# A change to a kernel

A Trainium2 kernel in raw Bass. Each change is traced through the code before it is run; then its result is given, and at the end why.

## The kernel

This version passes the check below. Parts that the changes do not touch are left out, as marked.

~~~python
from contextlib import ExitStack
import numpy as np
import concourse.bass as bass
from concourse import mybir
ALU = mybir.AluOpType
ACT = mybir.ActivationFunctionType
F32 = mybir.dt.float32
F16 = mybir.dt.float16
BF16 = mybir.dt.bfloat16
I32 = mybir.dt.int32
U16 = mybir.dt.uint16
P = 128
C = 512
S = 64
SIDE = 8
J = C // P
NQ = 4
GC = 16
GROUPS = C // GC
SL = GC * S
FU = NQ * SL
UNIT = NQ * (P // GROUPS)
BANK = 512
PAIRS = GC // 2
HEAD = TAIL = 4
SLOTS = 4
EPS = 1e-5
ST = 6
TAPS = 9
CG = 32
IMG = 16
PACK = 1024.0
WORD = 64.0
OFFSET = float(CG * TAPS)
ROOT = 32.0
BATCH = 4
HELPED = 3
PARTS = 4 * NQ - HELPED
RANKS = 6 * 2 * NQ
SIGNS = ['++++----', '+++--+--', '+-+++--+', '+--++-+-', '+-+-++-+', '++---+++', '+++-+-+-', '++-++-++']
def clifford_terms():
    bits = [0, 1, 2, 4, 3, 5, 6, 7]
    table = np.zeros((8, 8, 8), np.float32)
    for k in range(8):
        for q in range(8):
            table[k, bits.index(bits[k] ^ bits[q]), q] = 1.0 if SIGNS[k][q] == "+" else -1.0
    return table
def two_layer_kernel(nc, x, w0, b0, conv_w, g1, be1, g2, be2, prelu_a, ident_in, quarter_in, clif_in, pick_in, route_in, out):
    N = x.shape[0]
    B = N // UNIT
    T2 = (B // 2) * J
# ... lines 52 to 54 left out
    ob = out.rearrange("(u n m) (g c) h w -> u (m g) n (c h w)", n=NQ, m=4, g=GROUPS)
    y_dram = nc.dram_tensor("y_scratch", [B // 4, 4 * P * FU], F32).ap()
    h_dram = nc.dram_tensor("h_scratch", [B // 4, 2 * P * FU], I32).ap()
    y_unit = y_dram.rearrange("b (p c u f) -> b u p c f", p=P, c=GC, u=4)
    y_four = y_dram.rearrange("b (p q f) -> b q p f", p=P, q=4)
    h_four = h_dram.rearrange("b (p q f) -> b q p f", p=P, q=4)
    y_chan = y_dram.rearrange("b (v m k c f) -> (b v) k c m f", v=2, m=2, k=J, c=P)
    h_chan = h_dram.rearrange("b (v m k c f) -> (b v) k c m f", v=2, m=2, k=J, c=P)
    with ExitStack() as ctx:
        def sb(name, shape, dt=F32):
            return ctx.enter_context(nc.sbuf_tensor(name, shape, dt))
        def sem(name):
            return ctx.enter_context(nc.semaphore(name))
        ring_x = sb("ring_x", [P, SLOTS, FU])
        ring_y = sb("ring_y", [P, 2, FU])
        low = sb("low", [P, 2 * FU + 2 * SLOTS * SL])
        late = sb("late", [P, 2, 2048])
        early = sb("early", [P, GC * P])
        gn = sb("gn", [P, B, 2, NQ])
# ... lines 74 to 128 left out
        bn2_q = sb("bn2_q", [P, GC, 2])
# ... lines 130 to 132 left out
        gnb = sb("gnb", [P, 3, 4, 2, NQ])
# ... lines 134 to 142 left out
        frame = late_16[:, J * TAPS * P:J * TAPS * P + 2 * IMG * S].rearrange("p (k f) -> p k f", k=2)
        prep_y = ring_y[:, :, :].rearrange("p s f -> p (s f)")
        cw = prep_y[:, 0:J * CG * TAPS].rearrange("p (k f) -> p k f", k=J)
        cw_cent = prep_y[:, 2048:2048 + J * CG * TAPS].rearrange("p (k f) -> p k f", k=J)
        cw_sign = prep_y[:, 4096:4096 + J * TAPS * P // 2].bitcast(BF16).rearrange("p (k t f) -> p k t f", k=J, t=TAPS)
        clif = prep_y[0:S, 6912:6912 + 8 * P].rearrange("p (k f) -> p k f", k=8)
        psT = ctx.enter_context(nc.psum_tensor("psT", [P, 2, SL], F32))
        psV = ctx.enter_context(nc.psum_tensor("psV", [P, 2, SL], F32))
        h_acc = [psT[:, 0, :], psT[:, 1, :], psV[:, 0, :], psV[:, 1, :]]
        def y2_slot(s):
            return ring_x[:, s // 2, 2048 * (s % 2):2048 * (s % 2) + 2048]
        def word_slot(s):
            return ring_x[:, 2, 1024 * s:1024 * s + 1024].bitcast(I32)
        def sign_slot(s):
            return ring_x[:, 3, 1024 * s:1024 * s + 1024].bitcast(F16)
        def sign_half(s, e):
            return sign_slot(s).rearrange("p (r e f) -> p e r f", e=2, f=NQ * SIDE)[:, e]
        def y3_slot(s):
            slot = ring_y[:, s, :] if s < 2 else low[:, 0:FU]
            return slot.rearrange("p (c d e n f) -> p c d e n f", c=4, d=2, e=2, n=NQ)
        def h3_slot(s):
            slot = low[:, 3 * FU + 2048 * s:3 * FU + 2048 * (s + 1)] if s < 2 else late[:, 1, :]
            return slot.bitcast(I32)
        def out_slot(s):
            slot = ring_x[:, 2 * s:2 * s + 2, :].rearrange("p s f -> p (s f)") if s < 2 else low[:, FU:3 * FU]
            return slot.rearrange("p (e d n f) -> p e d n f", e=2, d=2, n=NQ)
        def relu_slot(m):
            return late[:, 0, SL * (m % 2):SL * (m % 2 + 1)]
        const_loaded = sem("const_loaded")
        cleared = sem("cleared")
# ... lines 173 to 199 left out
        u_small = sem("u_small")
        y_done = sem("y_done")
        y_last = sem("y_last")
        y_stored = [sem(f"y_stored{s}") for s in range(2)]
        cell = sem("cell")
        pivoted = sem("pivoted")
        bn1_step = sem("bn1_step")
# ... lines 207 to 210 left out
        bn1_routed = sem("bn1_routed")
        y2_loaded = [sem(f"y2_loaded{s}") for s in range(SLOTS)]
        signed = sem("signed")
        packed = sem("packed")
        conv_done = sem("conv_done")
# ... lines 216 to 219 left out
        h_stored = [sem(f"h_stored{s}") for s in range(SLOTS)]
# ... lines 221 to 225 left out
        y3_loaded = [sem(f"y3_loaded{s}") for s in range(3)]
        h3_loaded = [sem(f"h3_loaded{s}") for s in range(3)]
        bn2_scaled = sem("bn2_scaled")
        gn_copied = sem("gn_copied")
        affine_done = sem("affine_done")
        relu_done = sem("relu_done")
        x1_rebuilt = sem("x1_rebuilt")
        x1_helped = sem("x1_helped")
# ... lines 234 to 236 left out
        added = sem("added")
        out_stored = [sem(f"out_stored{s}") for s in range(3)]
        def rounds(eng, body, total, head=HEAD):
            loops = (total - head - TAIL) // SLOTS
            for c in range(head):
                body(0, c)
            with eng.Fori(0, loops) as i:
                for c in range(head, head + SLOTS):
                    body(i, c)
            for c in range(head, head + TAIL):
                body(loops, c)
        def from_round(i, c, n):
            return not (isinstance(i, int) and SLOTS * i + c < n)
        def until(i, c, n):
            return not (isinstance(i, int) and SLOTS * i + c >= n)
        def row(ap, b):
            if isinstance(b, int):
                return ap[b]
            one = ap[bass.ds(b, 1)]
            return one.rearrange("a p f -> (a p) f") if len(one.shape) == 3 else one.rearrange(
                "a p n f -> (a p) n f")
        N_CONST = 16
        SCALES = 8
        CELLS = 8
# ... lines 261 to 263 left out
        def _(sp):
            def load_x(i, c):
                s = c % SLOTS
                sp.dma_start(ring_x[:, s, :].rearrange("p (n f) -> p n f", n=NQ), row(xb, SLOTS * i + c)).then_inc(
                    x_loaded[s], 16)
            load_x(0, 0)
# ... lines 270 to 285 left out
            def store_y(i, c):
                b = SLOTS * i + c
                sp.wait_ge(y_done, 4 * b + 4)
                sp.dma_start(row(y_unit[:, c % SLOTS], i + c // SLOTS), ring_y[:, c % 2, :].rearrange("p (c f) -> p c f", c=GC)).then_inc(
                    y_stored[c % 2], 16)
            def pass1(i, c):
                b = SLOTS * i + c
                if until(i, c, B - 3):
                    if from_round(i, c, 1):
                        sp.wait_ge(evicted, 4 * b)
                    load_x(i, c + 3)
                if from_round(i, c, 2):
                    store_y(i, c - 2)
            rounds(sp, pass1, B)
            def load_y2(i, c):
                s = c % SLOTS
                sp.dma_start(y2_slot(s).rearrange("p (m f) -> p m f", m=2),
                             row(y_chan[:, c % J], i + c // J)).then_inc(y2_loaded[s], 16)
            sp.wait_ge(evicted, 4 * (B - 2))
            sp.wait_ge(y_stored[0], 32)
            sp.wait_ge(y_stored[1], 32)
            for c in range(SLOTS):
                load_y2(0, c)
            loops1 = (B - SLOTS) // SLOTS
            store_y(loops1, SLOTS - 2)
            sp.wait_ge(y_last, NQ)
            sp.dma_start(y_unit[B // 4 - 1, SLOTS - 1], ring_y[:, 1, :].rearrange("p (c f) -> p c f", c=GC)).then_inc(y_stored[1], 16)
            for s in range(2):
                sp.wait_ge(y_stored[s], 16 * (B // 2))
            def store_h(i, c):
                t = SLOTS * i + c
                sp.wait_ge(unpacked, t + 1)
                sp.dma_start(row(h_chan[:, c % J], i + c // J),
                             word_slot(c % SLOTS).rearrange("p (m f) -> p m f", m=2)).then_inc(h_stored[c % SLOTS], 16)
            def pass2(i, c):
                t = SLOTS * i + c
                if until(i, c, T2 - SLOTS):
                    sp.wait_ge(signed, t + 1)
                    load_y2(i, c + SLOTS)
                if from_round(i, c, 3):
                    store_h(i, c - 3)
            rounds(sp, pass2, T2, 2 * HEAD)
            def load_y3(t):
                sp.dma_start(y3_slot(t % 3).rearrange("p c d e n f -> p (c d e n f)"),
                             y_four[t // 4, t % 4]).then_inc(y3_loaded[t % 3], 16)
            def load_h3(t):
                sp.dma_start(h3_slot(t % 3), h_four[t // 4, t % 4]).then_inc(h3_loaded[t % 3], 16)
            for s in range(SLOTS):
                sp.wait_ge(h_stored[s], 32)
            loops2 = (T2 - SLOTS) // SLOTS
            for c in range(1, SLOTS):
                store_h(loops2, c)
                load_y3(c - 1)
                if c < 3:
                    load_h3(c - 1)
            load_h3(2)
            for s in range(SLOTS):
                sp.wait_ge(h_stored[s], 16 * (T2 // SLOTS))
            def store_out(pair, e):
                for d in range(2):
                    sp.dma_start(ob[4 * (pair // 2) + 2 * d + e][:, :, 512 * (pair % 2):512 * (pair % 2) + 512],
                                 out_slot(pair % 3)[:, e, d]).then_inc(out_stored[pair % 3], 16)
            def pass3(t):
                if t >= 2:
                    sp.wait_ge(added, 4 * (t // 2 * 2))
                    store_out(t // 2 - 1, t % 2)
                if t + 3 < T3:
                    sp.wait_ge(affine_done, 4 * t + 4)
                    load_h3(t + 3)
                    sp.wait_ge(x1_rebuilt, PARTS * (t + 1))
                    load_y3(t + 3)
            for t in range(T3):
                pass3(t)
            sp.wait_ge(added, 4 * T3)
            for e in range(2):
                store_out(T3 // 2 - 1, e)
            for s in range(3):
                sp.wait_ge(out_stored[s], 64 * ((T3 // 2 + 2 - s) // 3))
        @block.gpsimd
        def _(pool):
# ... lines 366 to 389 left out
                pool.tensor_tensor(split[:, k, 5, :], rest[:, 1, :], unit_ones[:, :], ALU.mult).then_inc(x_scaled, 1)
            def normalise_z(i, c, j):
                b, s = SLOTS * i + c, c % SLOTS
                if j == 0:
                    pool.wait_ge(u_small, b + 1)
                    if from_round(i, c, 2):
                        pool.wait_ge(y_stored[c % 2], 16 * (2 * i + c // 2))
                    pool.sem_inc(y_begun)
                pool.tensor_scalar(
                    ring_y[:, c % 2, :].rearrange("p (r n s) -> p n r s", r=GC, n=NQ)[:, j],
                    ring_z[:, c % 2, SL * j:SL * (j + 1)].rearrange("p (r s) -> p r s", r=GC),
                    u_r[:, s, j:j + 1], u_nm[:, s, j:j + 1], ALU.mult, ALU.add).then_inc(y_done, 1)
            def u_scale(i, c):
                b, s = SLOTS * i + c, c % SLOTS
                kept = gn[:, b, :, :] if isinstance(b, int) else gn[:, bass.ds(b, 1), :, :].rearrange(
                    "p a m n -> p (a m) n")
                pool.wait_ge(z_agged, 4 * b + 4)
                pool.tensor_tensor(u_ve[:, c % 2, :], z_agg[:, s, :, 1], eps[:, :], ALU.add).then_inc(u_ve_done, 1)
                pool.tensor_scalar(u_neg[:, c % 2, :], z_agg[:, s, :, 0], -1.0, None, ALU.mult).then_inc(u_ve_done, 1)
                pool.tensor_copy(kept[:, 0, :], z_agg[:, s, :, 0])
                pool.wait_ge(u_ve_done, 2 * b + 1)
                pool.tensor_tensor(u_r[:, s, :], u_ve[:, c % 2, :], minus_half[:, 0:NQ], ALU.pow).then_inc(u_r_done, 1)
                pool.wait_ge(u_r_done, b + 1)
                pool.wait_ge(u_ve_done, 2 * b + 2)
                pool.tensor_tensor(u_nm[:, s, :], u_neg[:, c % 2, :], u_r[:, s, :], ALU.mult)
                pool.tensor_tensor(u_r2[:, s, :], u_r[:, s, :], u_r[:, s, :], ALU.mult)
                pool.tensor_tensor(kept[:, 1, :], u_ve[:, c % 2, :], u_r[:, s, :], ALU.mult).then_inc(u_small, 1)
            def wide(ap):
                return ap.unsqueeze(2).to_broadcast([P, NQ, GC])
# ... lines 419 to 442 left out
            def pass1(i, c):
                if until(i, c, B - 1):
                    x_scale(i, c + 1)
                if from_round(i, c, 2):
                    cells(i, c - 2)
                if from_round(i, c, 1):
                    u_scale(i, c - 1)
                    for j in range(NQ):
                        normalise_z(i, c - 1, j)
# ... lines 452 to 464 left out
        def _(act):
            act.wait_ge(const_loaded, 16 * N_CONST)
            act.wait_ge(cleared, 1)
            for g in range(P // CG):
                rows = slice(CG * g, CG * g + CG)
                act.activation(cw_sign[rows, :, :, rows],
                               cw[rows, :, :].rearrange("p k (i t) -> p k t i", t=TAPS), ACT.Sign).then_inc(cw_signed, 1)
            act.wait_ge(w_centred, J)
            for k in range(J):
                act.activation(cw_cent[:, k, :], cw_cent[:, k, :], ACT.Abs,
                               accum_out=wabs[:, k:k + 1]).then_inc(w_abs_done, 1)
            def copy_turned(i, c, n):
                step = 4 * (SLOTS * i + c) + n
                act.wait_ge(turned, step + 1)
                if from_round(i, c, 1) or n >= SLOTS:
                    act.wait_ge(mixed, step - 3)
                act.activation(ring_gT[:, n % SLOTS, :], psT[:, n % 2, :], ACT.Copy).then_inc(gT_done, 1)
            def x_mean(i, c, j):
                s = c % SLOTS
                if j == 0:
                    act.wait_ge(x_loaded[s], 16 * (i + c // SLOTS + 1))
                act.activation(ring_g[:, 2 * (j % 2), :], ring_x[:, s, SL * j:SL * (j + 1)], ACT.Copy,
                               scale=-1.0 / (SL * ROOT), accum_out=x_ms[:, s, 0, j:j + 1]).then_inc(x_meaned, 1)
            def x_square(i, c, j):
                s = c % SLOTS
                act.wait_ge(x_meaned, 4 * (SLOTS * i + c) + j + 1)
                act.activation(ring_g[:, 2 * (j % 2) + 1, :], ring_x[:, s, SL * j:SL * (j + 1)], ACT.Square,
                               bias=x_ms[:, s, 0, j:j + 1], scale=1.0 / ROOT,
                               accum_out=x_var[:, s, j:j + 1]).then_inc(x_squared, 1)
            def copy_rank(i, c):
                act.wait_ge(rank_turned, SLOTS * i + c + 1)
                act.activation(rank_lhs[:, c % 2, :], psT[:, 1, 0:P // 2].bitcast(BF16), ACT.Copy).then_inc(
                    rank_done, 1)
# ... lines 498 to 507 left out
            def pass1(i, c):
                for j in range(NQ):
                    ahead = until(i, c, B - 2)
                    if ahead:
                        x_mean(i, c + 2, j)
                    if j == 3 and until(i, c, B - 1):
                        copy_rank(i, c + 1)
                    if j > 0 and ahead:
                        x_square(i, c + 2, j - 1)
                    elif j == 0 and until(i, c, B - 1):
                        x_square(i, c + 1, NQ - 1)
                    if j < 2 or until(i, c, B - 1):
                        copy_turned(i, c, j + 2)
            rounds(act, pass1, B)
            act.wait_ge(u_small, B)
            act.wait_ge(y_stored[1], 16 * (B // 2 - 1))
            for j in range(NQ):
                act.activation(ring_y[:, 1, :].rearrange("p (r n s) -> p n r s", r=GC, n=NQ)[:, j],
                               ring_z[:, 1, SL * j:SL * (j + 1)].rearrange("p (r s) -> p r s", r=GC), ACT.Identity,
                               bias=u_nm[:, SLOTS - 1, j:j + 1], scale=u_r[:, SLOTS - 1, j:j + 1]).then_inc(y_last, 1)
            def take_sign(i, c):
                t, s = SLOTS * i + c, c % SLOTS
                act.wait_ge(y2_loaded[s], 16 * (i + c // SLOTS + 1))
                if from_round(i, c, 2):
                    act.wait_ge(packed, t - 1)
                act.activation(sign_slot(c % 2).rearrange("p (a n b) -> p n a b", a=SIDE, n=2 * IMG),
                               y2_slot(s).rearrange("p (n a b) -> p n a b", n=2 * IMG, a=SIDE),
                               ACT.Sign, bias=bn1_c[:, c % J, 1:2], scale=bn1_c[:, c % J, 0:1]).then_inc(signed, 1)
            def unpack(i, c):
                t, s = SLOTS * i + c, c % SLOTS
                act.wait_ge(conv_done, t + 1)
                if from_round(i, c, SLOTS):
                    act.wait_ge(h_stored[s], 16 * (i + c // SLOTS))
                    act.wait_ge(h_counted, t - 3)
                act.activation(word_slot(s).rearrange("p (n a b) -> p a n b", n=IMG, a=SIDE),
                               h_acc[s].rearrange("p (a n b) -> p a n b", n=IMG, a=SIDE),
                               ACT.Copy, bias=OFFSET * WORD * (PACK + 1.0), scale=WORD).then_inc(unpacked, 1)
            act.wait_ge(bn1_ready, 1)
            def pass2(i, c):
                take_sign(i, c)
                if from_round(i, c, 2):
                    unpack(i, c - 2)
# ... lines 550 to 553 left out
            def relu(t, m):
                ch = 4 * (t % 4) + m
                act.wait_ge(affine_done, 4 * t + m + 1)
                if t > 0 or m > 1:
                    act.wait_ge(combined, 4 * t + m - 1)
                act.activation(relu_slot(m), h_acc[m], ACT.Relu, bias=minus_b2[:, ch:ch + 1],
                               scale=-1.0).then_inc(relu_done, 1)
            def rebuild_x1(t, part):
                u, n, half, g = part // NQ, part % NQ, t % 2, t // 4 % 3
                act.activation(out_slot(t // 2 % 3)[:, u % 2, u // 2, n, 4 * S * half:4 * S * (half + 1)].rearrange(
                                   "p (c f) -> p c f", f=S),
                               y3_slot(t % 3)[:, :, u // 2, u % 2, n], ACT.Identity, bias=gnb[:, g, u, 0, n:n + 1],
                               scale=gnb[:, g, u, 1, n:n + 1]).then_inc(x1_rebuilt, 1)
            act.wait_ge(bn2_scaled, 3)
            def pass3(t):
                pair = t // 2
                act.wait_ge(gn_copied, t // 4 + 1)
                act.wait_ge(y3_loaded[t % 3], 16 * (t // 3 + 1))
                if t % 2 == 0 and pair >= 3:
                    act.wait_ge(out_stored[pair % 3], 64 * (pair // 3))
                for m in range(4):
                    for part in range(max(4 * m, HELPED), 4 * m + 4):
                        rebuild_x1(t, part)
                    relu(t, m)
            for t in range(T3):
                pass3(t)
        @block.vector
        def _(dve):
            steps = [0]
            def step(ins, signal=prep, count=steps):
                count[0] += 1
                ins.then_inc(signal, 1)
                dve.wait_ge(signal, count[0])
# ... lines 587 to 600 left out
            for k in range(J):
                step(dve.bn_stats(wtup[:, k, :], cw[:, k, :]))
                step(dve.bn_aggr(wagg[:, k, :], wtup[:, k, :]))
                dve.tensor_scalar(cw_cent[:, k, :], cw[:, k, :], wagg[:, k, 0:1], None,
                                  ALU.subtract).then_inc(w_centred, 1)
            dve.tensor_scalar(wvar[:, :], wagg[:, :, 1], taken / (taken - 1), None, ALU.mult).then_inc(w_var_done, 1)
            dve.wait_ge(w_rstd_done, 1)
            dve.wait_ge(w_abs_done, J)
# ... lines 609 to 612 left out
            for d in range(2):
                rows = slice(S * d, S * d + S)
                dve.tensor_copy(W0T[rows, rows].rearrange("p (o k) -> p k o", k=8),
                                psV[rows, 1, 0:S].rearrange("p (k o) -> p k o", k=8)).then_inc(w0_ready, 1)
            dve.wait_ge(rows_summed, 1)
            val = rows_f[:, 0, :]
# ... lines 619 to 638 left out
            def evict(i, c, j):
                b, s = SLOTS * i + c, c % SLOTS
                dve.wait_ge(mixed, 4 * b + j + 1)
                if from_round(i, c, 2):
                    dve.wait_ge(y_done, 4 * b + j - 7)
                cols = slice(SL * j, SL * (j + 1))
                dve.scalar_tensor_tensor(out=ring_z[:, c % 2, cols], in0=psV[:, j % 2, :], scalar=x_r[:, s, j:j + 1],
                                         in1=ring_x[:, s, cols], op0=ALU.mult, op1=ALU.add).then_inc(evicted, 1)
            def z_stat(i, c, j, pairs=range(PAIRS)):
                s = c % SLOTS
                if pairs[0] == 0:
                    if j == 0 and from_round(i, c, SLOTS):
                        dve.wait_ge(cell, CELLS * (SLOTS * i + c - 3))
                    dve.wait_ge(evicted, 4 * (SLOTS * i + c) + j + 1)
                for r in pairs:
                    last = dve.bn_stats(z_tup[:, s, j, 2 * r:2 * r + 2, :].rearrange("p h t -> p (h t)"),
                                        ring_z[:, c % 2, SL * j + 2 * S * r:SL * j + 2 * S * (r + 1)].rearrange(
                                            "p (h s) -> p s h", h=2))
                if pairs[-1] == PAIRS - 1:
                    last.then_inc(z_counted, 1)
            def z_aggregate(i, c, j):
                s = c % SLOTS
                dve.bn_aggr(z_agg[:, s, j, :], z_tup[:, s, j, :, :].rearrange("p c t -> p (c t)")).then_inc(z_agged, 1)
            def slice_before(i, c, j, n):
                return (i, c, j - n) if j >= n else (i, c - 1, j - n + NQ)
            def pass1(i, c):
                b = SLOTS * i + c
                for j in range(NQ):
                    counted = j > 1 or from_round(i, c, 1)
                    evict(i, c, j)
                    if counted:
                        dve.wait_ge(z_counted, 4 * b + j - 1)
                    if j > 0 or from_round(i, c, 1):
                        z_stat(*slice_before(i, c, j, 1), range(1))
                    if counted:
                        z_aggregate(*slice_before(i, c, j, 2))
                    if j > 0 or from_round(i, c, 1):
                        z_stat(*slice_before(i, c, j, 1), range(1, PAIRS))
# ... lines 677 to 716 left out
            WIDE = SLOTS * BATCH
            def pack(i, c):
                t = WIDE * i + c
                dve.wait_ge(signed, t + 1)
                if not (isinstance(i, int) and t < 2):
                    dve.wait_ge(conv_done, t - 1)
                dve.scalar_tensor_tensor(out=frame[:, c % 2, :].rearrange("p (r f) -> p r f", f=NQ * SIDE),
                                         in0=sign_half(c % 2, 1), scalar=PACK, in1=sign_half(c % 2, 0),
                                         op0=ALU.mult, op1=ALU.add).then_inc(packed, 1)
            def h_stat(i, c):
                dve.wait_ge(unpacked, WIDE * i + c + 1)
                parts = word_slot(c % SLOTS).bitcast(U16)
                for q in range(4):
                    last = dve.bn_stats(h_tup[:, c % J, c // J, q, :], parts[:, BANK * q:BANK * (q + 1)])
                last.then_inc(h_counted, 1)
            def h_aggregate(k):
                tuples = h_tup[:, k, :, :, :].rearrange("p a q t -> p (a q) t")
                for e in range(2):
                    last = dve.bn_aggr(h_agg[:, k, e, :], tuples[:, :, 3 * e:3 * e + 3])
                last.then_inc(h_agged, 1)
            def h_keep(batch):
                to = h_mv[:, batch] if isinstance(batch, int) else h_mv[:, bass.ds(batch, 1)].rearrange("p a k e m -> p (a k) e m")
                dve.wait_ge(h_agged, J * batch + J)
                dve.tensor_scalar(to, h_agg[:, :, :, :], 1.0, None, ALU.mult).then_inc(h_kept, 1)
            def pass2(i, c, begun=True):
                t = WIDE * i + c
                lag = begun or c >= 3
                if begun and c == 3:
                    dve.wait_ge(h_counted, t - 3)
                if begun and c == 5:
                    dve.wait_ge(h_kept, i)
                pack(i, c)
                if begun and c == 3:
                    for k in range(J):
                        h_aggregate(k)
                if begun and c == 3:
                    dve.wait_ge(h_agged, J * i)
                if lag and c >= 3:
                    h_stat(i, c - 3)
                elif lag:
                    h_stat(i - 1, c - 3 + WIDE)
                if begun and c == 4:
                    h_keep(i - 1)
# ... lines 760 to 765 left out
            for c in range(WIDE - 3, WIDE):
                h_stat(loops - 1, c)
            dve.wait_ge(h_counted, T2)
            for k in range(J):
                h_aggregate(k)
# ... lines 771 to 813 left out
            dve.wait_ge(bn2_routed, 2)
            dve.tensor_scalar(minus_b2[:, :], psT[:, 1, 0:GC], -1.0, None, ALU.mult).then_inc(bn2_scaled, 1)
            dve.tensor_scalar(scale_l[:, :], psT[:, 0, 0:GC], 1.0 / WORD, None, ALU.mult).then_inc(bn2_scaled, 1)
            dve.tensor_scalar(bn2_q[:, :, :].rearrange("p j s -> p s j"), psT[:, :, 0:GC], 1.0, None, ALU.mult).then_inc(
                bn2_scaled, 1)
            dve.wait_ge(bn2_scaled, 3)
            for s in range(SLOTS):
                dve.wait_ge(h_stored[s], 16 * (T2 // SLOTS))
            def copy_gn(b):
                if b >= 3:
                    dve.wait_ge(x1_rebuilt, PARTS * (4 * b - 8))
                dve.tensor_scalar(gnb[:, b % 3, :, :, :], gn[:, 4 * b:4 * b + 4, :, :], 1.0, None, ALU.mult).then_inc(
                    gn_copied, 1)
            def affine(t, m):
                ch = 4 * (t % 4) + m
                if m == 0:
                    dve.wait_ge(y3_loaded[t % 3], 16 * (t // 3 + 1))
                    dve.wait_ge(h3_loaded[t % 3], 16 * (t // 3 + 1))
                if t > 0:
                    dve.wait_ge(added, 4 * t + m - 3)
                parts = h3_slot(t % 3).bitcast(U16).rearrange("p (c d f e) -> p c e d f", c=4, d=2, e=2)
                for e in range(2):
                    scale = scale_l[:, ch:ch + 1] if e == 0 else bn2_q[:, ch, 0:1]
                    last = dve.scalar_tensor_tensor(out=h_acc[m][:, BANK * e:BANK * (e + 1)].rearrange("p (d f) -> p d f", d=2),
                                                    in0=parts[:, m, e], scalar=scale,
                                                    in1=y3_slot(t % 3)[:, m, :, e].rearrange("p d n f -> p d (n f)"),
                                                    op0=ALU.mult, op1=ALU.add)
                last.then_inc(affine_done, 1)
            def help_x1(t, part):
                half, g, pair, u, n = t % 2, t // 4 % 3, t // 2, part // NQ, part % NQ
                if part == 0:
                    dve.wait_ge(gn_copied, t // 4 + 1)
                    if t % 2 == 0 and pair >= 3:
                        dve.wait_ge(out_stored[pair % 3], 64 * (pair // 3))
                dve.tensor_scalar(out_slot(pair % 3)[:, u % 2, u // 2, n, 4 * S * half:4 * S * (half + 1)].rearrange(
                                      "p (c f) -> p c f", f=S),
                                  y3_slot(t % 3)[:, :, u // 2, u % 2, n], gnb[:, g, u, 1, n:n + 1],
                                  gnb[:, g, u, 0, n:n + 1], ALU.mult, ALU.add).then_inc(x1_helped, 1)
            def finish(t, m):
                ch, at = 4 * (t % 4) + m, 4 * (t % 2) + m
                if m == 0:
                    dve.wait_ge(x1_rebuilt, PARTS * (t + 1))
                    dve.wait_ge(x1_helped, HELPED * (t + 1))
                dve.wait_ge(combined, 4 * t + m + 1)
                values = out_slot(t // 2 % 3).rearrange("p e d n f -> p (e d n) f")[:, :, S * at:S * (at + 1)]
                dve.scalar_tensor_tensor(out=values, in0=h_acc[m].rearrange("p (r f) -> p r f", f=S),
                                         scalar=bn2_q[:, ch, 1:2], in1=values,
                                         op0=ALU.add, op1=ALU.add).then_inc(added, 1)
            dve.wait_ge(banks_opened, 1)
            def pass3(t):
                if t % 4 == 0:
                    copy_gn(t // 4)
                for m in range(4):
                    affine(t, m)
                    if m == 3:
                        finish(t, 0)
                    elif t > 0:
                        finish(t - 1, m + 1)
                    if m < HELPED:
                        help_x1(t, m)
            for t in range(T3):
# ... lines 875 to 878 left out
        def _(pe):
            def turn(i, c, j):
                s = c % SLOTS
                step = 4 * (SLOTS * i + c) + j
                if j == 0:
                    pe.wait_ge(x_loaded[s], 16 * (i + c // SLOTS + 1))
                if from_round(i, c, 1) or j >= 2:
                    pe.wait_ge(gT_done, step - 1)
                for r in range(PAIRS):
                    last = pe.transpose(psT[:, j % 2, P * r:P * (r + 1)],
                                        ring_x[:, s, SL * j + P * r:SL * j + P * (r + 1)], ident[:, :])
                last.then_inc(turned, 1)
            def turn_rank(i, c):
                b = SLOTS * i + c
                pe.wait_ge(x_scaled, SCALES * b + SCALES)
                pe.transpose(psT[:, 1, 0:P // 2].bitcast(BF16), split_all[:, c % 2, :], identb[:, :]).then_inc(rank_turned, 1)
            def product(i, c, j):
                step = 4 * (SLOTS * i + c) + j
                if from_round(i, c, 1) or j >= 2:
                    pe.wait_ge(evicted, step - 1)
                for h in range(2):
                    pe.matmul(psV[:, j % 2, BANK * h:BANK * (h + 1)], rank_lhs[:, c % 2, :], rank_rhs[:, j, :],
                              start=True, stop=False)
                    for r in range(4 * h, 4 * h + 4):
                        last = pe.matmul(psV[:, j % 2, P * r:P * (r + 1)], ring_gT[:, j, P * r:P * (r + 1)], W0T[:, :],
                                         start=False, stop=(r % 4 == 3))
                last.then_inc(mixed, 1)
# ... lines 906 to 926 left out
            def pass1(i, c):
                b = SLOTS * i + c
                for j in range(NQ):
                    more = j < 2 or until(i, c, B - 1)
                    pe.wait_ge(gT_done, 4 * b + j + 1)
                    if j == 3 and more:
                        turn_rank(i, c + 1)
                    product(i, c, j)
                    if j == 3 and more:
                        pe.wait_ge(rank_done, b + 2)
                    if more:
                        turn(i, c + j // 2, (j + 2) % NQ)
# ... lines 939 to 948 left out
            def inside(first, count, shift):
                return range(max(first, -shift), min(first + count, SIDE - shift))
            def pass2(i, c):
                t, s = SLOTS * i + c, c % SLOTS
                pe.wait_ge(packed, t + 1)
                if from_round(i, c, SLOTS):
                    pe.wait_ge(unpacked, t - 3)
                rows = frame[:, c % 2, :].rearrange("p (r b) -> p r b", b=SIDE)
                sums = h_acc[s].rearrange("p (r b) -> p r b", b=SIDE)
                for h in range(2):
                    for tap in taps:
                        dy, dx = tap // 3 - 1, tap % 3 - 1
                        a, b = inside(4 * h, 4, dy), inside(0, SIDE, dx)
                        last = pe.matmul(sums[:, IMG * a.start:IMG * a.stop, b.start:b.stop], conv_wT[:, c % J, tap, :],
                                         rows[:, IMG * (a.start + dy):IMG * (a.stop + dy), b.start + dx:b.stop + dx],
                                         start=(tap == taps[0]), stop=(tap == taps[-1]))
                last.then_inc(conv_done, 1)
# ... lines 966 to 975 left out
            def pass3(t):
                for m in range(4):
                    pe.wait_ge(relu_done, 4 * t + m + 1)
                    for e in range(2):
                        last = pe.matmul(h_acc[m][:, BANK * e:BANK * (e + 1)], diag[:, 4 * (t % 4) + m, :],
                                         relu_slot(m)[:, BANK * e:BANK * (e + 1)], start=False, stop=True, skip_group_check=True)
                    last.then_inc(combined, 1)
            for t in range(T3):
                pass3(t)
_NAMES = ["x", "L0_conv_weight", "L0_conv_bias", "L1_conv_conv_w", "L1_conv_bn1_gamma", "L1_conv_bn1_beta",
# ... lines 986 to 990 left out
    for r, part in enumerate((0, 1, 2, 0, 1, 0)):
# ... lines 992 to 998 left out
    group, part = np.arange(GROUPS), np.arange(P)
# ... lines 1000 to 1005 left out
def kernel(**inputs):
    import concourse.bacc as bacc
    from concourse.bass_utils import run_bass_kernel_spmd
    nc = bacc.Bacc("TRN2", target_bir_lowering=False, num_devices=1)
    arrays = {f"in_{n}": np.ascontiguousarray(inputs[n]) for n in _NAMES}
    arrays.update(constants())
    args = [nc.dram_tensor(n, a.shape, mybir.dt.from_np(a.dtype), kind="ExternalInput").ap()
            for n, a in arrays.items()]
    out = nc.dram_tensor("out", inputs["x"].shape, F32, kind="ExternalOutput").ap()
    two_layer_kernel(nc, *args, out)
    r = run_bass_kernel_spmd(nc, [arrays], core_ids=[0])
    return r.results[0]["out"]
~~~

## The check

Each version is built for the chip and then run in the instruction-level simulator with its race detector on. The run must end, and the outputs must be finite and agree with the reference within bounds. A version can fail by a data race, a semaphore race, a deadlock, NaN or inf, wrong values, a read of memory that it has not written, or a refusal by the build. The simulator fills memory that was never written with NaN and refuses most reads of bytes that still belong to an earlier tile.

## Change 1, to the kernel above

~~~diff
--- before.py
+++ after.py
@@ -150,22 +150,37 @@
         psV = ctx.enter_context(nc.psum_tensor("psV", [P, 2, SL], F32))
         h_acc = [psT[:, 0, :], psT[:, 1, :], psV[:, 0, :], psV[:, 1, :]]
         def y2_slot(s):
-            return ring_x[:, s // 2, 2048 * (s % 2):2048 * (s % 2) + 2048]
+            return ring_y[:, s // 2, 2048 * (s % 2):2048 * (s % 2) + 2048]
         def word_slot(s):
-            return ring_x[:, 2, 1024 * s:1024 * s + 1024].bitcast(I32)
+            return low[:, FU + 1024 * s:FU + 1024 * s + 1024].bitcast(I32)
         def sign_slot(s):
-            return ring_x[:, 3, 1024 * s:1024 * s + 1024].bitcast(F16)
+            return low[:, 2 * FU + 1024 * s:2 * FU + 1024 * s + 1024].bitcast(F16)
         def sign_half(s, e):
             return sign_slot(s).rearrange("p (r e f) -> p e r f", e=2, f=NQ * SIDE)[:, e]
+        def y_home(c, last):
+            return ring_x[:, c % SLOTS, :] if last else ring_y[:, c % 2, :]
         def y3_slot(s):
             slot = ring_y[:, s, :] if s < 2 else low[:, 0:FU]
             return slot.rearrange("p (c d e n f) -> p c d e n f", c=4, d=2, e=2, n=NQ)
+        def y3_tile(t):
+            if t < 4:
+                return ring_x[:, :, SL * t:SL * (t + 1)].rearrange("p (d e) (c n f) -> p c d e n f", e=2, c=4, n=NQ)
+            return y3_slot((t - 4) % 3)
+        def four(t):
+            return (t // 4 - 1) % (B // 4)
         def h3_slot(s):
             slot = low[:, 3 * FU + 2048 * s:3 * FU + 2048 * (s + 1)] if s < 2 else late[:, 1, :]
             return slot.bitcast(I32)
-        def out_slot(s):
-            slot = ring_x[:, 2 * s:2 * s + 2, :].rearrange("p s f -> p (s f)") if s < 2 else low[:, FU:3 * FU]
+        def out_slot(pair):
+            s = pair % 3
+            if pair in (1, 2):
+                return ring_x[:, :, 2048 * (s - 1):2048 * s].rearrange("p (e d) (n f) -> p e d n f", e=2, n=NQ)
+            slot = ring_x[:, 2 * s - 2:2 * s, :].rearrange("p s f -> p (s f)") if s > 0 else low[:, FU:3 * FU]
             return slot.rearrange("p (e d n f) -> p e d n f", e=2, d=2, n=NQ)
+        def out_parts(pair):
+            if pair in (1, 2):
+                return [out_slot(pair)[:, r // 2, r % 2] for r in range(4)]
+            return [out_slot(pair).rearrange("p e d n f -> p (e d n) f")]
         def relu_slot(m):
             return late[:, 0, SL * (m % 2):SL * (m % 2 + 1)]
         const_loaded = sem("const_loaded")
@@ -200,6 +215,7 @@
         u_small = sem("u_small")
         y_done = sem("y_done")
         y_last = sem("y_last")
+        y_kept = sem("y_kept")
         y_stored = [sem(f"y_stored{s}") for s in range(2)]
         cell = sem("cell")
         pivoted = sem("pivoted")
@@ -286,7 +302,9 @@
             def store_y(i, c):
                 b = SLOTS * i + c
                 sp.wait_ge(y_done, 4 * b + 4)
-                sp.dma_start(row(y_unit[:, c % SLOTS], i + c // SLOTS), ring_y[:, c % 2, :].rearrange("p (c f) -> p c f", c=GC)).then_inc(
+                home = y_home(c, isinstance(b, int) and b >= B - SLOTS)
+                sp.dma_start(row(y_unit[:, c % SLOTS], i + c // SLOTS), home.rearrange("p (c f) -> p c f", c=GC)).then_inc(
+                    y_kept if isinstance(b, int) and b >= B - SLOTS else
                     y_stored[c % 2], 16)
             def pass1(i, c):
                 b = SLOTS * i + c
@@ -297,54 +315,62 @@
                 if from_round(i, c, 2):
                     store_y(i, c - 2)
             rounds(sp, pass1, B)
+            def half_four(i, c):
+                v = i + c // J
+                return (v if v < 2 else B // 2 + v - 4 if v < 4 else v - 2) if isinstance(v, int) else i + (c // J - 2)
             def load_y2(i, c):
                 s = c % SLOTS
                 sp.dma_start(y2_slot(s).rearrange("p (m f) -> p m f", m=2),
-                             row(y_chan[:, c % J], i + c // J)).then_inc(y2_loaded[s], 16)
+                             row(y_chan[:, c % J], half_four(i, c))).then_inc(y2_loaded[s], 16)
             sp.wait_ge(evicted, 4 * (B - 2))
-            sp.wait_ge(y_stored[0], 32)
-            sp.wait_ge(y_stored[1], 32)
+            sp.wait_ge(y_stored[0], 16 * (B // 2 - 2))
+            sp.wait_ge(y_stored[1], 16 * (B // 2 - 2))
             for c in range(SLOTS):
                 load_y2(0, c)
             loops1 = (B - SLOTS) // SLOTS
             store_y(loops1, SLOTS - 2)
             sp.wait_ge(y_last, NQ)
-            sp.dma_start(y_unit[B // 4 - 1, SLOTS - 1], ring_y[:, 1, :].rearrange("p (c f) -> p c f", c=GC)).then_inc(y_stored[1], 16)
-            for s in range(2):
-                sp.wait_ge(y_stored[s], 16 * (B // 2))
+            sp.dma_start(y_unit[B // 4 - 1, SLOTS - 1], ring_x[:, SLOTS - 1, :].rearrange("p (c f) -> p c f", c=GC)).then_inc(y_kept, 16)
             def store_h(i, c):
                 t = SLOTS * i + c
                 sp.wait_ge(unpacked, t + 1)
-                sp.dma_start(row(h_chan[:, c % J], i + c // J),
+                sp.dma_start(row(h_chan[:, c % J], half_four(i, c)),
                              word_slot(c % SLOTS).rearrange("p (m f) -> p m f", m=2)).then_inc(h_stored[c % SLOTS], 16)
             def pass2(i, c):
                 t = SLOTS * i + c
                 if until(i, c, T2 - SLOTS):
+                    if not from_round(i, c, 5) and t == 4:
+                        sp.wait_ge(y_kept, 16 * SLOTS)
                     sp.wait_ge(signed, t + 1)
                     load_y2(i, c + SLOTS)
                 if from_round(i, c, 3):
                     store_h(i, c - 3)
-            rounds(sp, pass2, T2, 2 * HEAD)
+            rounds(sp, pass2, T2, 5 * HEAD)
             def load_y3(t):
-                sp.dma_start(y3_slot(t % 3).rearrange("p c d e n f -> p (c d e n f)"),
-                             y_four[t // 4, t % 4]).then_inc(y3_loaded[t % 3], 16)
+                k = t - 4
+                sp.dma_start(y3_tile(t).rearrange("p c d e n f -> p (c d e n f)"),
+                             y_four[four(t), t % 4]).then_inc(y3_loaded[k % 3], 16)
             def load_h3(t):
-                sp.dma_start(h3_slot(t % 3), h_four[t // 4, t % 4]).then_inc(h3_loaded[t % 3], 16)
+                sp.dma_start(h3_slot(t % 3), h_four[four(t), t % 4]).then_inc(h3_loaded[t % 3], 16)
             for s in range(SLOTS):
-                sp.wait_ge(h_stored[s], 32)
+                sp.wait_ge(h_stored[s], 64)
             loops2 = (T2 - SLOTS) // SLOTS
-            for c in range(1, SLOTS):
-                store_h(loops2, c)
-                load_y3(c - 1)
-                if c < 3:
-                    load_h3(c - 1)
+            load_h3(0)
+            load_h3(1)
+            store_h(loops2, 1)
+            load_y3(6)
+            store_h(loops2, 2)
+            sp.wait_ge(signed, T2)
+            load_y3(4)
+            store_h(loops2, 3)
             load_h3(2)
+            load_y3(5)
             for s in range(SLOTS):
                 sp.wait_ge(h_stored[s], 16 * (T2 // SLOTS))
             def store_out(pair, e):
                 for d in range(2):
-                    sp.dma_start(ob[4 * (pair // 2) + 2 * d + e][:, :, 512 * (pair % 2):512 * (pair % 2) + 512],
-                                 out_slot(pair % 3)[:, e, d]).then_inc(out_stored[pair % 3], 16)
+                    sp.dma_start(ob[4 * four(2 * pair) + 2 * d + e][:, :, 512 * (pair % 2):512 * (pair % 2) + 512],
+                                 out_slot(pair)[:, e, d]).then_inc(out_stored[pair % 3], 16)
             def pass3(t):
                 if t >= 2:
                     sp.wait_ge(added, 4 * (t // 2 * 2))
@@ -352,8 +378,9 @@
                 if t + 3 < T3:
                     sp.wait_ge(affine_done, 4 * t + 4)
                     load_h3(t + 3)
-                    sp.wait_ge(x1_rebuilt, PARTS * (t + 1))
-                    load_y3(t + 3)
+                    if t >= 4:
+                        sp.wait_ge(x1_rebuilt, PARTS * (t + 1))
+                        load_y3(t + 3)
             for t in range(T3):
                 pass3(t)
             sp.wait_ge(added, 4 * T3)
@@ -390,13 +417,14 @@
                 pool.tensor_tensor(split[:, k, 5, :], rest[:, 1, :], unit_ones[:, :], ALU.mult).then_inc(x_scaled, 1)
             def normalise_z(i, c, j):
                 b, s = SLOTS * i + c, c % SLOTS
+                kept = isinstance(b, int) and b >= B - SLOTS
                 if j == 0:
                     pool.wait_ge(u_small, b + 1)
-                    if from_round(i, c, 2):
+                    if from_round(i, c, 2) and not kept:
                         pool.wait_ge(y_stored[c % 2], 16 * (2 * i + c // 2))
                     pool.sem_inc(y_begun)
                 pool.tensor_scalar(
-                    ring_y[:, c % 2, :].rearrange("p (r n s) -> p n r s", r=GC, n=NQ)[:, j],
+                    y_home(c, kept).rearrange("p (r n s) -> p n r s", r=GC, n=NQ)[:, j],
                     ring_z[:, c % 2, SL * j:SL * (j + 1)].rearrange("p (r s) -> p r s", r=GC),
                     u_r[:, s, j:j + 1], u_nm[:, s, j:j + 1], ALU.mult, ALU.add).then_inc(y_done, 1)
             def u_scale(i, c):
@@ -520,9 +548,8 @@
                         copy_turned(i, c, j + 2)
             rounds(act, pass1, B)
             act.wait_ge(u_small, B)
-            act.wait_ge(y_stored[1], 16 * (B // 2 - 1))
             for j in range(NQ):
-                act.activation(ring_y[:, 1, :].rearrange("p (r n s) -> p n r s", r=GC, n=NQ)[:, j],
+                act.activation(ring_x[:, SLOTS - 1, :].rearrange("p (r n s) -> p n r s", r=GC, n=NQ)[:, j],
                                ring_z[:, 1, SL * j:SL * (j + 1)].rearrange("p (r s) -> p r s", r=GC), ACT.Identity,
                                bias=u_nm[:, SLOTS - 1, j:j + 1], scale=u_r[:, SLOTS - 1, j:j + 1]).then_inc(y_last, 1)
             def take_sign(i, c):
@@ -560,17 +587,23 @@
                                scale=-1.0).then_inc(relu_done, 1)
             def rebuild_x1(t, part):
                 u, n, half, g = part // NQ, part % NQ, t % 2, t // 4 % 3
-                act.activation(out_slot(t // 2 % 3)[:, u % 2, u // 2, n, 4 * S * half:4 * S * (half + 1)].rearrange(
+                act.activation(out_slot(t // 2)[:, u % 2, u // 2, n, 4 * S * half:4 * S * (half + 1)].rearrange(
                                    "p (c f) -> p c f", f=S),
-                               y3_slot(t % 3)[:, :, u // 2, u % 2, n], ACT.Identity, bias=gnb[:, g, u, 0, n:n + 1],
+                               y3_tile(t)[:, :, u // 2, u % 2, n], ACT.Identity, bias=gnb[:, g, u, 0, n:n + 1],
                                scale=gnb[:, g, u, 1, n:n + 1]).then_inc(x1_rebuilt, 1)
             act.wait_ge(bn2_scaled, 3)
             def pass3(t):
                 pair = t // 2
                 act.wait_ge(gn_copied, t // 4 + 1)
-                act.wait_ge(y3_loaded[t % 3], 16 * (t // 3 + 1))
+                if t >= 4:
+                    act.wait_ge(y3_loaded[(t - 4) % 3], 16 * ((t - 4) // 3 + 1))
+                if t in (2, 4):
+                    act.wait_ge(affine_done, 4 * t)
+                    act.wait_ge(x1_helped, HELPED * t)
                 if t % 2 == 0 and pair >= 3:
                     act.wait_ge(out_stored[pair % 3], 64 * (pair // 3))
+                if t in (8, 10):
+                    act.wait_ge(out_stored[3 - pair % 3], 64)
                 for m in range(4):
                     for part in range(max(4 * m, HELPED), 4 * m + 4):
                         rebuild_x1(t, part)
@@ -822,12 +855,13 @@
             def copy_gn(b):
                 if b >= 3:
                     dve.wait_ge(x1_rebuilt, PARTS * (4 * b - 8))
-                dve.tensor_scalar(gnb[:, b % 3, :, :, :], gn[:, 4 * b:4 * b + 4, :, :], 1.0, None, ALU.mult).then_inc(
+                dve.tensor_scalar(gnb[:, b % 3, :, :, :], gn[:, 4 * four(4 * b):4 * four(4 * b) + 4, :, :], 1.0, None, ALU.mult).then_inc(
                     gn_copied, 1)
             def affine(t, m):
                 ch = 4 * (t % 4) + m
                 if m == 0:
-                    dve.wait_ge(y3_loaded[t % 3], 16 * (t // 3 + 1))
+                    if t >= 4:
+                        dve.wait_ge(y3_loaded[(t - 4) % 3], 16 * ((t - 4) // 3 + 1))
                     dve.wait_ge(h3_loaded[t % 3], 16 * (t // 3 + 1))
                 if t > 0:
                     dve.wait_ge(added, 4 * t + m - 3)
@@ -836,18 +870,22 @@
                     scale = scale_l[:, ch:ch + 1] if e == 0 else bn2_q[:, ch, 0:1]
                     last = dve.scalar_tensor_tensor(out=h_acc[m][:, BANK * e:BANK * (e + 1)].rearrange("p (d f) -> p d f", d=2),
                                                     in0=parts[:, m, e], scalar=scale,
-                                                    in1=y3_slot(t % 3)[:, m, :, e].rearrange("p d n f -> p d (n f)"),
+                                                    in1=y3_tile(t)[:, m, :, e].rearrange("p d n f -> p d (n f)"),
                                                     op0=ALU.mult, op1=ALU.add)
                 last.then_inc(affine_done, 1)
             def help_x1(t, part):
                 half, g, pair, u, n = t % 2, t // 4 % 3, t // 2, part // NQ, part % NQ
                 if part == 0:
                     dve.wait_ge(gn_copied, t // 4 + 1)
+                    if t in (2, 4):
+                        dve.wait_ge(x1_rebuilt, PARTS * t)
                     if t % 2 == 0 and pair >= 3:
                         dve.wait_ge(out_stored[pair % 3], 64 * (pair // 3))
-                dve.tensor_scalar(out_slot(pair % 3)[:, u % 2, u // 2, n, 4 * S * half:4 * S * (half + 1)].rearrange(
+                    if t in (8, 10):
+                        dve.wait_ge(out_stored[3 - pair % 3], 64)
+                dve.tensor_scalar(out_slot(pair)[:, u % 2, u // 2, n, 4 * S * half:4 * S * (half + 1)].rearrange(
                                       "p (c f) -> p c f", f=S),
-                                  y3_slot(t % 3)[:, :, u // 2, u % 2, n], gnb[:, g, u, 1, n:n + 1],
+                                  y3_tile(t)[:, :, u // 2, u % 2, n], gnb[:, g, u, 1, n:n + 1],
                                   gnb[:, g, u, 0, n:n + 1], ALU.mult, ALU.add).then_inc(x1_helped, 1)
             def finish(t, m):
                 ch, at = 4 * (t % 4) + m, 4 * (t % 2) + m
@@ -855,10 +893,14 @@
                     dve.wait_ge(x1_rebuilt, PARTS * (t + 1))
                     dve.wait_ge(x1_helped, HELPED * (t + 1))
                 dve.wait_ge(combined, 4 * t + m + 1)
-                values = out_slot(t // 2 % 3).rearrange("p e d n f -> p (e d n) f")[:, :, S * at:S * (at + 1)]
-                dve.scalar_tensor_tensor(out=values, in0=h_acc[m].rearrange("p (r f) -> p r f", f=S),
-                                         scalar=bn2_q[:, ch, 1:2], in1=values,
-                                         op0=ALU.add, op1=ALU.add).then_inc(added, 1)
+                parts = out_parts(t // 2)
+                rows = SL // S // len(parts)
+                for r, part in enumerate(parts):
+                    values = part[:, :, S * at:S * (at + 1)]
+                    last = dve.scalar_tensor_tensor(
+                        out=values, in0=h_acc[m][:, S * rows * r:S * rows * (r + 1)].rearrange("p (r f) -> p r f", f=S),
+                        scalar=bn2_q[:, ch, 1:2], in1=values, op0=ALU.add, op1=ALU.add)
+                last.then_inc(added, 1)
             dve.wait_ge(banks_opened, 1)
             def pass3(t):
                 if t % 4 == 0:
~~~

### Trace

1. Hunks in order.
 - Slot helpers: `y2_slot` moves to ring_y, `word_slot` and `sign_slot` to low. New `y_home`, `y3_tile`, `four`, `out_parts`. `out_slot` now takes a pair.
 - New semaphore `y_kept`.
 - SP: the last four units are stored from ring_x. `half_four` reorders pass 2, with a head of 20. Prologue loads of pass 3 are reordered; `store_out` goes by `four`.
 - Pool: `normalise_z` writes kept units to ring_x and skips the y_stored wait.
 - ACT: the last unit goes to ring_x, and its y_stored wait is removed. `rebuild_x1` and `pass3` get new tiles and waits.
 - DVE: `copy_gn`, `affine`, `help_x1`, `finish` follow.

2. Sizes. SL=1024, FU=4096, low is 16384 words. Word slots take 4096..8191, sign slots 8192..10239, `h3_slot(0/1)` 12288..16383, `y3_slot(2)` 0..4095, and `out_slot` for pair%3==0 takes 4096..12287. Within pass 2 nothing printed overlaps. Nothing grows in SBUF.

3. Do kept units overwrite live x? Unit b≥B-4 goes to `ring_x[:, c % SLOTS, :]`, where its own x lay. Pool writes after u_small b+1, which follows z_agged, then evicted. Evict is the last reader of that x: PE's turn precedes mixed, and x_square feeds the scale evict needs. `load_x` stops at unit B-1, so no load refills the slot. The removed ACT wait guarded ring_y[:,1], no longer written there. Closed.

4. Which units count as kept? Pool's tail has i=loops as an integer and normalises c-1, so b=B-5..B-2. B-5 is not kept; B-4, B-3, B-2 are. In the Fori, b reaches at most B-6. SP's tail stores B-6..B-3, then `store_y(loops1, 2)` stores B-2 and the last DMA B-1. Thus y_kept receives four DMAs, 64, and the wait `16 * SLOTS` asks for all of them. y_stored gets (B-4)/2 each, matching `16 * (B // 2 - 2)`.

5. Is ring_y free for y2? That full y_stored wait covers every store out of ring_y, and later normalisations write ring_x. load_y2(0..3) therefore overwrites nothing live.

6. `half_four`: v=0,1 give halves 0,1; v=2,3 give B/2-2, B/2-1; v≥4 gives v-2. At t=4 SP waits y_kept, then loads t=8, the first kept half. The head of 20 keeps that t an integer. In the Fori, c=20..23: loads have (c+4)//4=6, so i+4, equal to (i+6)-2; stores have c-3=17..20, so i+2 or i+3. Each half appears once, loads and stores agree, and statistics do not depend on the order. The tail starts at 4*loops+20, so the final t is T2-1. The shape of x is not printed; for B≥12 the loop count is not negative, and the t=8, 10 cases together with `b >= 3` suit B≥16.

7. Are low's new users safe after pass 1? The printed uses point to ring_z, ring_g and ring_gT living there; their definitions are left out. ACT's last reads of ring_z[:,1] come before take_sign, and unpack waits for conv_done, which follows signed and packed and so covers them; bn1_ready comes after all statistics. Whether a left-out line uses low or ring_x in pass 2 cannot be seen.

8. Prologue. `sp.wait_ge(h_stored[s], 64)` means t≤15 stored, which includes the last group's t=8..15. ACT's unpack waits for the previous store of its slot, so one store per semaphore is in flight and 64 is unambiguous. `load_h3(2)` goes to late[:,1], where frame lies; it follows store_h of T2-1, hence unpacked T2 and every matmul. load_y3(6) goes to low[0:FU]. load_y3(4) and (5) hit ring_y, but `sp.wait_ge(signed, T2)` comes first.

9. Layout of `y3_tile(t<4)`. DRAM rows are p, c16, u, 256; a tile q holds c=4q..4q+3. A kept slot u holds [c16][n s], so columns 1024t..1024t+1023 with u=(d e) give c, n, f. That matches. In `affine`, (n f) has strides 64 and 1 and merges. `four(0..3)` is the last group, used alike for gn, h, y and out.

10. Are tiles 0..3 visible to readers without y3_loaded? Pool and ACT writes lead through y_done/y_last to the stores, to y_kept at SP, then to y2_loaded for ACT and h3_loaded for DVE. The same chain shows the stores finished reading ring_x before any output overwrites it.

11. Pair 1 (t=2) writes ring_x columns 0..2047, tiles 0 and 1. ACT waits affine_done 8 and x1_helped 6. DVE waits x1_rebuilt 26, already met by finish(1,0). Pair 2 (t=4) covers tiles 2 and 3, with 16, 12 and 52. Do these waits cycle? affine(1,3) needs added 4, which needs relu(0,3), in ACT's pass3(0); no cycle.

12. Pair 4 (t=8) fills ring_x slots 0,1, overlapping pairs 1 and 2. It waits out_stored[1] 64 and `out_stored[3 - pair % 3]`, index 2. Pair 5 waits index 2 and 1. Pair 2 is stored by SP at t=6,7; before the second store SP needs affine_done 28 and x1_rebuilt 91, both from t=6. That ends without a cycle. Pair 0 and pair 3 share low; ACT's first write there follows gn_copied, which follows DVE's full h_stored waits.

13. y3 refill: at t≥4 SP loads t+3 into slot (t-4)%3, the slot of tile t, after affine_done 4t+4 (behind help_x1 on DVE) and x1_rebuilt. Targets `16 * ((t - 4) // 3 + 1)` agree.

14. `finish` for pairs 1 and 2: four parts, 4 rows each, columns 256r of h_acc in (e d n) order, as before. One PSUM input, one SBUF input; `added` rises on the last, on a strict FIFO engine.

15. Weighing: no fault was found in the printed lines. The riskiest new access is pair 1's output written over kept tiles 0 and 1, closed by `act.wait_ge(affine_done, 4 * t)` with x1_helped and DVE's x1_rebuilt wait. What remains is the unseen aliasing of low and ring_x. The forecast is a pass.

Verdict before the run: it passes the check (chance of passing: 84 in 100).

### Result

The version passed the check. It also gave the right result on a Trainium2 chip.

## Why change 1 passed

A near version failed with a semaphore race:

~~~text
SemaphoreRace: SP (I-194) waits for semaphore $135 y_stored0 >= 992, which can be met by SP (I-185) (incremented it to 992) and also by SP (I-189) (incremented it to 1008): on hardware the wait may pass after either.
~~~

From that version to this one:

~~~diff
--- before.py
+++ after.py
@@ -216,4 +216,5 @@
         y_done = sem("y_done")
         y_last = sem("y_last")
+        y_kept = sem("y_kept")
         y_stored = [sem(f"y_stored{s}") for s in range(2)]
         cell = sem("cell")
@@ -304,4 +305,5 @@
                 home = y_home(c, isinstance(b, int) and b >= B - SLOTS)
                 sp.dma_start(row(y_unit[:, c % SLOTS], i + c // SLOTS), home.rearrange("p (c f) -> p c f", c=GC)).then_inc(
+                    y_kept if isinstance(b, int) and b >= B - SLOTS else
                     y_stored[c % 2], 16)
             def pass1(i, c):
@@ -329,5 +331,5 @@
             store_y(loops1, SLOTS - 2)
             sp.wait_ge(y_last, NQ)
-            sp.dma_start(y_unit[B // 4 - 1, SLOTS - 1], ring_x[:, SLOTS - 1, :].rearrange("p (c f) -> p c f", c=GC)).then_inc(y_stored[1], 16)
+            sp.dma_start(y_unit[B // 4 - 1, SLOTS - 1], ring_x[:, SLOTS - 1, :].rearrange("p (c f) -> p c f", c=GC)).then_inc(y_kept, 16)
             def store_h(i, c):
                 t = SLOTS * i + c
@@ -339,6 +341,5 @@
                 if until(i, c, T2 - SLOTS):
                     if not from_round(i, c, 5) and t == 4:
-                        for s in range(2):
-                            sp.wait_ge(y_stored[s], 16 * (B // 2))
+                        sp.wait_ge(y_kept, 16 * SLOTS)
                     sp.wait_ge(signed, t + 1)
                     load_y2(i, c + SLOTS)
~~~

The easiest place to break was the hand-over from pass 1 to pass 2. Here SP waits until every store out of ring_y has landed before `load_y2` overwrites ring_y, while the stores of the last four units, now out of ring_x, may still be in flight.

The passing version waits `sp.wait_ge(y_stored[0], 16 * (B // 2 - 2))`, and the kept units count on another semaphore: `y_kept if isinstance(b, int) and b >= B - SLOTS else`. So y_stored stops at exactly the awaited total, and `sp.wait_ge(y_kept, 16 * SLOTS)` asks for all four kept stores at once, before the first kept half is loaded at t=4.

In the near version the kept stores also raised y_stored. The message shows it: the wait for 992 could be met by I-185, which raised y_stored0 to 992, or by I-189, which raised it to 1008. I-189 is likely a kept unit's store, issued before the wait. The skill page on DMA states the rule: a store's +16 is the sum of separate engine completions, so with two DMAs in flight on one semaphore the later one's increments can fill the earlier one's count. An old store could then still be reading ring_y when y2 lands, where the packets concerned run on different DMA engines. That corruption on a chip was not run.

The trace in hindsight. Steps 4 and 5 decided it: y_stored receives only (B-4)/2 stores each, matching `16 * (B // 2 - 2)`, and the four kept stores reach 64 on y_kept. The message's 992 fits: 16·(B/2-2)=992 gives B=128. Step 5 names the overwrite but not the shared-count hazard that the split removes; step 8 does name it for h_stored. Steps 6 and 7 rested on left-out lines, the shape of x and the aliasing in low and ring_x; the run settles both for the checker, and the chip run gave the right result.

To carry over. When a change adds DMAs to a semaphore whose earlier total is awaited while the new ones are in flight, check that the awaited value is all that can have been issued before the wait passes, or that each later DMA is issued only after the earlier ones have completed, as the stores on h_stored are; otherwise the new DMAs need a semaphore of their own.
